# A change to a kernel

A Trainium2 kernel in raw Bass. Each change is traced through the code before it is run; then its result is given, and at the end why.

## The inputs

The reference program's inputs, by name, type and shape:

~~~text
x: float32 [8, 512, 1024]
ctx_2048: float32 [8, 512, 1024]
g_xattn: float32 [1]
g_ffn: float32 [1]
L0_xattn_Wi: float32 [3072, 16]
L0_xattn_bi: float32 [16]
L0_xattn_Wf: float32 [3072, 16]
L0_xattn_bf: float32 [16]
L0_xattn_ln_scale: float32 [1024]
L0_ffn_router_w: float32 [16, 1024]
L0_ffn_gate_w: float32 [16, 1024, 512]
L0_ffn_up_w: float32 [16, 1024, 512]
L0_ffn_down_w: float32 [16, 512, 1024]
L0_ffn_shared_gate_w: float32 [1024, 1024]
L0_ffn_shared_up_w: float32 [1024, 1024]
L0_ffn_shared_down_w: float32 [1024, 1024]
~~~

## The kernel

This version passes the check below. Parts that the changes do not touch are left out, as marked.

~~~python
from contextlib import ExitStack
import numpy as np
import concourse.bass as bass
from concourse import mybir
from concourse.alu_op_type import AluOpType as ALU
P = 128
B, S, D = 8, 512, 1024
T = B * S
NH, DH = 16, 64
NE, FE, FS = 16, 512, 1024
KD = D // P
NCH = T // P
CPB = S // P
HV = DH + 1
HG = 4
NG = NH // HG
LN_EPS, H_EPS = 1e-5, 1e-6
MIN_TILES = 2
# ... lines 19 to 21 left out
PIECES = 12
GUP = 8
# ... lines 24 to 30 left out
def ge_apart(eng, past, *waits):
    for sem, n in waits:
        ge(eng, sem, n)
    eng.sem_inc(past, 1)
class Chain:
    def __init__(self, eng, sem):
        self.eng, self.sem, self.base, self.n = eng, sem, 0, 0
# ... lines 38 to 44 left out
    def link(self, ins):
        self.step(ins)
        self.settle()
def mix_block(nc, t, keep):
    f32, f32r, i32, u32 = mybir.dt.float32, mybir.dt.float32r, mybir.dt.int32, mybir.dt.uint32
    ACT, AX = mybir.ActivationFunctionType, mybir.AxisListType
    with ExitStack() as ctx:
        def sb(name, shape, dt=f32):
            return ctx.enter_context(nc.sbuf_tensor(name, shape, dt))
        def pb(name, shape, dt=f32):
            return ctx.enter_context(nc.psum_tensor(name, shape, dt))
        def sem(name):
            return ctx.enter_context(nc.semaphore(name))
        ident = keep["ident"]
        upper = sb("upper", [P, P])
        ones = sb("ones", [P, P])
        headsel = sb("headsel", [NH, P])
        headmask = sb("headmask", [NH, KD])
        w_gate = sb("w_gate", [P, 2 * KD, 2 * NH])
        gate_bias = sb("gate_bias", [P, 1])
        fold = sb("fold", [P, 2 * NH])
        rw = sb("rw", [P, KD, 2, NE], f32r)
        lns = sb("lns", [P, D])
        gx = sb("gx", [P, 2])
# ... lines 69 to 89 stand in the diff
        st1, mv1, rs1 = sb("st1", [P, 2, 6]), sb("mv1", [P, 2]), sb("rs1", [P, 2])
        st2, mv2, rs2 = sb("st2", [P, 2, 6]), sb("mv2", [P, 2]), sb("rs2", [P, 2])
        gparts = sb("gparts", [P, P])
# ... lines 93 to 104 left out
        hot_acc = keep["hot_acc"]
# ... lines 106 to 119 left out
        p_logit = p_small[:, 456:456 + 2 * NE]
        p_rank = p_small[:, 488:488 + NE]
        past = sem("past")
        scale_in = sem("scale_in")
        const_in, table_in, scat0, scat1 = sem("const_in"), sem("table_in"), sem("scat0"), sem("scat1")
        x_in = sem("x_in")
        ct_in = [sem(f"ct_in{n}") for n in range(2)]
        cv_in = [sem(f"cv_in{n}") for n in range(2)]
# ... lines 128 to 134 stand in the diff
        w_hi_rdy, w_split = sem("w_hi_rdy"), sem("w_split")
        pool_set, dve_set, act_set = sem("pool_set"), sem("dve_set"), sem("act_set")
        dve_steps, scaled_rdy = sem("dve_steps"), sem("scaled_rdy")
        var1, rs1_rdy, q_rdy = sem("var1"), sem("rs1_rdy"), sem("q_rdy")
        q_ps, q_sb, qs_sb = sem("q_ps"), sem("q_sb"), sem("qs_sb")
        xn_ps, xh_sb, xl_sb = sem("xn_ps"), sem("xh_sb"), sem("xl_sb")
        h_ps, hh_sb, hl_sb = sem("h_ps"), sem("hh_sb"), sem("hl_sb")
        gu_ps, tanh_rdy, silu_rdy, h_rdy = sem("gu_ps"), sem("tanh_rdy"), sem("silu_rdy"), sem("h_rdy")
        y_ps, z_rdy = sem("y_ps"), sem("z_rdy")
        gates_ps, gparts_rdy, absf_rdy, lnf_rdy = sem("gates_ps"), sem("gparts_rdy"), sem("absf_rdy"), sem("lnf_rdy")
        gt_ps, neg_g_rdy, rows_rdy, cols_ps, cols_rdy = (sem("gt_ps"), sem("neg_g_rdy"), sem("rows_rdy"),
# ... lines 146 to 149 left out
        sc_ps, c_rdy, u_ps, u_rdy, ds_ps, state_rdy = (
            sem("sc_ps"), sem("c_rdy"), sem("u_ps"), sem("u_rdy"), sem("ds_ps"), sem("state_rdy"))
        cen_rdy, sq_rdy, var_rdy, hrs_rdy, o_rdy, x1_rdy = (
            sem("cen_rdy"), sem("sq_rdy"), sem("var_rdy"), sem("hrs_rdy"), sem("o_rdy"), sem("x1_rdy"))
        var2, rs2_rdy, xn_rdy = sem("var2"), sem("rs2_rdy"), sem("xn_rdy")
        lg_ps, hot_rdy, rank_ps, pos_rdy = sem("lg_ps"), sem("hot_rdy"), sem("rank_ps"), sem("pos_rdy")
# ... lines 156 to 159 left out
        xn_rows = t["xn"].rearrange("(c p) d -> c p d", p=P)
        y_spare = t["y"].rearrange("(c p) d -> c p d", p=P)[MAX_TILES - SPARE:MAX_TILES]
        s_rows = t["s_row"].rearrange("(o k) s -> o k s", o=2)
        q_flat = q[:, :, :].rearrange("p h d -> p (h d)")
        sq_flat = sq[:, :, :].rearrange("p h d -> p (h d)")
        state_flat = state[:, :, :].rearrange("p k d -> p (k d)")
# ... lines 166 to 177 stand in the diff
        def schedule(eng, chain, stages, fori):
            def turn(b, j):
                for stage, part in TURN:
                    at = j + OFFSET[stage]
                    where = (b + at // CPB, at % CPB) if at // CPB else (b, at)
                    if isinstance(where[0], int) and not 0 <= where[0] < B:
                        continue
                    if stage in stages:
                        stages[stage](int(part), *where)
            for stage, part, j in AHEAD:
                if stage in stages:
                    stages[stage](part, 0, j)
            for j in range(CPB):
                turn(0, j)
            before = chain.n if chain else 0
            with fori(1, B - 1) as b:
                if chain:
                    chain.base = (b - 1) * chain.per
                for j in range(CPB):
                    turn(b, j)
                if chain:
                    assert chain.n - before == chain.per, (chain.n - before, chain.per)
            if chain:
                chain.base = (B - 3) * chain.per
            for j in range(CPB + 3):
                turn(B - 1, j)
# ... lines 204 to 223 left out
        def tr_before(stage, part, b, j):
# ... lines 225 to 228 left out
            while True:
# ... lines 230 to 232 left out
                stage, part = tr_turn[n]
                cj = at + OFFSET[stage]
                where = (b + cj // CPB, cj % CPB) if cj // CPB else (b, cj)
                if isinstance(b, int):
                    if b * CPB + at < 0:
                        return tr_done(*tr_ahead[-1][0:2], 0, tr_ahead[-1][2])
                    if not 0 <= where[0] < B:
                        continue
                return tr_done(stage, part, *where)
        def tr_done(stage, part, b, j):
            c = b * CPB + j
            if stage == "Q":
                return q_sb, 2 * c + part - 1
# ... lines 246 to 251 stand in the diff
        @block.sync
        def _(sp):
            def stage_x(part, b, j):
                c = b * CPB + j
                ge(sp, q_rdy, c)
                sp.dma_start(x[:, :], x_rows[c]).then_inc(x_in, 16)
# ... lines 258 to 260 left out
            def stage_t(part, b, j):
                c = b * CPB + j
                ge(sp, sc_ps, NG * (c - 1))
                sp.dma_start(ctx_t[:, j % 2], t["ctx_t"][c]).then_inc(ct_in[j % 2], 16)
            def stage_r(part, b, j):
                c = b * CPB + j
                ge(sp, z_out[j % 2], 16 * (2 * b + j // 2))
                if isinstance(c, int) and c < 2:
                    sp.wait_ge(w_split, PIECES - 1 + c)
                sp.dma_start(x1[:, j % 2, :], x_rows[c]).then_inc(x1_in[j % 2], 16)
# ... lines 271 to 280 left out
            def stage_w(part, b, j):
# ... lines 282 to 288 left out
            def stage_a(part, b, j):
# ... lines 290 to 310 left out
            def stage_f(part, b, j):
                c = b * CPB + j
                if part == 1 and j > 0:
# ... lines 314 to 316 left out
                    for o in range(2):
                        sp.dma_start(qs_t[DH * o:DH * o + DH, :, :].rearrange("p k s -> p (k s)"),
                                     s_rows[o].rearrange("k s -> (k s)").partition_broadcast(DH)).then_inc(sf_in, 16)
            def stage_e(part, b, j):
                c = b * CPB + j
                if part == 2:
                    ge(sp, xn_rdy, c + 1)
                    sp.dma_start(xn_rows[c], xn[:, :]).then_inc(xn_out, 16)
            def stage_j(part, b, j):
# ... lines 326 to 331 stand in the diff
            sp.dma_start(wv_raw, gate_rows[:, 2 * KD:3 * KD, :]).then_inc(const_in, 16)
            sp.wait_ge(dve_set, 5)
            sp.dma_start(gate_bias[0:2 * NH, :], t["gate_bias"].rearrange("(n o) -> n o", o=1)).then_inc(const_in, 16)
            sp.dma_start(rw_raw, t["rw"].rearrange("(k p) n -> p k n", p=P)).then_inc(const_in, 16)
            def load_scales():
# ... lines 337 to 340 left out
                sp.dma_start(t["lists"].rearrange("(p n) o -> p (n o)", p=P),
                             sq_flat[:, 0:(NE * CAP + P) // P].bitcast(i32)).then_inc(table_in, 16)
                for n in range(SPARE - NCH):
                    sp.dma_start(y_spare[NCH + n], x_rows[n]).then_inc(fill_in, 16)
            def stage_p(part, b, j):
# ... lines 346 to 354 stand in the diff
        def _(pool):
            nc.gpsimd.memset(sq_flat[:, 0:(NE * CAP + P) // P], 0.0).then_inc(pool_set, 1)
# ... lines 357 to 365 left out
            nc.gpsimd.affine_select(out=headmask[:, :], in_=headmask[:, :], compare_op=ALU.is_ge, fill=0.0,
                                    base=0, pattern=[[-2, KD]], channel_multiplier=1).then_inc(pool_set, 1)
            pool.wait_ge(pool_set, 8)
            nc.gpsimd.affine_select(out=headmask[:, :], in_=headmask[:, :], compare_op=ALU.is_ge, fill=0.0,
                                    base=1, pattern=[[2, KD]], channel_multiplier=-1).then_inc(pool_set, 1)
            nc.gpsimd.iota(tok_all[:, :], pattern=[[P, NCH]], base=0, channel_multiplier=1).then_inc(pool_set, 1)
            nc.gpsimd.iota(iota_e[:, :], pattern=[[1, NE]], base=0, channel_multiplier=0,
                           allow_small_or_imprecise_dtypes=True).then_inc(pool_set, 1)
            def stage_l(part, b, j):
# ... lines 375 to 377 left out
            def stage_a(part, b, j):
# ... lines 379 to 393 left out
            def stage_c(part, b, j):
# ... lines 395 to 398 left out
            def stage_d(part, b, j):
                c = b * CPB + j
                if part == 1:
# ... lines 402 to 404 left out
                    nc.gpsimd.tensor_tensor(sq_flat, sq_flat, lns[:, :], ALU.mult).then_inc(scaled_rdy, 1)
            def stage_e(part, b, j):
# ... lines 407 to 410 left out
                if part == 4:
                    if isinstance(c, int) and c == 0:
                        pool.wait_ge(table_in, 16)
                    ge(pool, pos_rdy, c + 1)
                    for k, done in ((0, scat0), (1, scat1)):
                        ge_apart(pool, past, (done, 16 * c))
                        nc.gpsimd.indirect_dma_start(
# ... lines 418 to 425 stand in the diff
            nc.scalar.activation(rw[:, :, 0, :], rw_raw, ACT.Copy).then_inc(act_set, 1)
            def stage_p(part, b, j):
                if turn_is_first(b, j):
# ... lines 429 to 431 left out
                    nc.scalar.activation(lns[:, :], lns[:, :], ACT.Copy, scale=gx[:, 0:1]).then_inc(act_set, 1)
                    nc.scalar.activation(keep["tgf"][:, :], gx[:, 1:2], ACT.Copy).then_inc(act_set, 1)
            def stage_w(part, b, j):
                if part > 0 and isinstance(b, int) and b == 0 and j < 2:
                    p = 6 * j + part - 1
                    act.wait_ge(wp_in[wp_slot(p)], wp_count(p))
                    nc.scalar.activation(w_hi[:, p, :], w_slot[wp_slot(p)], ACT.Copy).then_inc(w_hi_rdy, 1)
            def stage_q(part, b, j):
# ... lines 440 to 446 left out
            def stage_f(part, b, j):
# ... lines 448 to 451 left out
            def stage_n(part, b, j):
# ... lines 453 to 458 left out
            def stage_a(part, b, j):
# ... lines 460 to 481 left out
            def stage_b(part, b, j):
# ... lines 483 to 492 left out
            def stage_c(part, b, j):
                c = b * CPB + j
                if part == 1:
# ... lines 496 to 498 left out
                    nc.scalar.activation(sq[:, :, :], uc[:, j % 2, :, 0:DH], ACT.Square).then_inc(sq_rdy, 1)
            def stage_e(part, b, j):
# ... lines 501 to 504 left out
            def stage_u(part, b, j):
                c = b * CPB + j
                act.wait_ge(gu_ps, c + 1)
                ge(act, h_ps, c)
                nc.scalar.activation(th[:, :], p_g[:, :], ACT.Tanh, scale=0.5).then_inc(tanh_rdy, 1)
            def stage_h(part, b, j):
                c = b * CPB + j
# ... lines 512 to 518 stand in the diff
            chain = Chain(dve, dve_steps)
            chain.per = DVE_PER_BATCH
            step, settle, link = chain.step, chain.settle, chain.link
            nc.vector.memset(ones[:, :], 1.0).then_inc(dve_set, 1)
            nc.vector.memset(hot_acc[:, :], 0.0).then_inc(dve_set, 1)
            for n in range(2):
                nc.vector.memset(ctx_v[:, n, :, DH:HV], 1.0).then_inc(dve_set, 1)
# ... lines 526 to 528 left out
            nc.vector.tensor_reduce(out=headsel[:, 0:1], in_=idv[:, 0, :], axis=AX.X, op=ALU.add).then_inc(dve_set, 1)
            nc.vector.tensor_reduce(out=headsel[:, DH:DH + 1], in_=idv[:, 1, :], axis=AX.X, op=ALU.add).then_inc(dve_set, 1)
            nc.vector.tensor_reduce(out=fold[:, :], in_=ident[:, :].rearrange("p (g n) -> p n g", n=2 * NH), axis=AX.X, op=ALU.add).then_inc(dve_set, 1)
# ... lines 532 to 536 left out
            nc.vector.tensor_tensor(w_gate[:, KD:2 * KD, :], w_gate[:, KD:2 * KD, :], wv_raw, ALU.add).then_inc(dve_set, 1)
# ... lines 538 to 540 left out
            def stage_w(part, b, j):
# ... lines 542 to 546 left out
            def stage_l(part, b, j):
# ... lines 548 to 554 left out
            def stage_q(part, b, j):
# ... lines 556 to 561 left out
            def stage_a(part, b, j):
# ... lines 563 to 602 left out
            def stage_f(part, b, j):
# ... lines 604 to 609 left out
            def stage_s(part, b, j):
# ... lines 611 to 613 left out
            def stage_b(part, b, j):
# ... lines 615 to 624 left out
                if part == 4 and j < CPB - 1:
# ... lines 626 to 631 left out
                    for m in range(2):
                        half = state[:, 4 * m:4 * m + 4, :].rearrange("p j d -> p (j d)")
                        dve.wait_ge(ds_ps, 2 * n + m + 1)
                        if j > 0:
                            ins = nc.vector.tensor_tensor(half, half, p_u[m][:, 0:4 * HV], ALU.add)
                        else:
                            ins = nc.vector.tensor_copy(half, p_u[m][:, 0:4 * HV])
                        ins.then_inc(state_rdy, 1)
            def stage_c(part, b, j):
# ... lines 641 to 668 left out
            def stage_e(part, b, j):
# ... lines 670 to 720 left out
            def stage_n(part, b, j):
# ... lines 722 to 727 left out
            def stage_u(part, b, j):
                c = b * CPB + j
                dve.wait_ge(tanh_rdy, c + 1)
                nc.vector.scalar_tensor_tensor(out=th[:, :], in0=th[:, :], scalar=1.0, in1=p_g[:, :],
                                               op0=ALU.add, op1=ALU.mult).then_inc(silu_rdy, 1)
                dve.wait_ge(silu_rdy, c + 1)
                nc.vector.scalar_tensor_tensor(out=th[:, :], in0=th[:, :], scalar=0.5, in1=p_up[:, :],
                                               op0=ALU.mult, op1=ALU.mult).then_inc(h_rdy, 1)
# ... lines 736 to 740 left out
            def stage_j(part, b, j):
                c = b * CPB + j
                for n, p_y in enumerate((p_g, p_up)):
                    half = slice(512 * n, 512 * n + 512)
                    if isinstance(c, int) and c == 0:
                        dve.wait_ge(act_set, 4)
                    dve.wait_ge(y_ps, 2 * c + n + 1)
# ... lines 748 to 754 stand in the diff
            dve.wait_ge(rank_ps, NCH)
            dve.wait_ge(hot_rdy, NCH)
        @block.tensor
        def _(pe):
# ... lines 759 to 768 left out
            def stage_q(part, b, j):
# ... lines 770 to 774 left out
            def stage_n(part, b, j):
# ... lines 776 to 783 left out
            def stage_a(part, b, j):
# ... lines 785 to 813 left out
            def gate_up(part, b, j):
# ... lines 815 to 828 left out
            def stage_y(part, b, j):
                c = b * CPB + j
                n, first = (part - 1) // 2, (part - 1) % 2 == 0
# ... lines 832 to 869 left out
            def stage_b(part, b, j):
# ... lines 871 to 880 left out
                if part == 4:
                    if j < CPB - 1:
                        pe.wait_ge(ks_rdy, states_done(b, j) + 1)
                        for m in range(2):
# ... lines 885 to 890 left out
                            last.then_inc(ds_ps, 1)
            def stage_e(part, b, j):
                c = b * CPB + j
                if part == 3:
                    pe.wait_ge(xl_sb, 2 * c + 2)
                    pe.wait_ge(cols_rdy, 2 * capped(c + 4, NCH))
                    pe.wait_ge(dec_sb, decays_at_router(b, j))
                    for k in range(KD):
                        for a in range(2):
                            last = nc.tensor.matmul(p_logit, xt[:, a, k, :], rw[:, k, :, :].rearrange("p a e -> p (a e)"),
                                                    start=(k == 0 and a == 0), stop=(k == KD - 1 and a == 1))
                    last.then_inc(lg_ps, 1)
                if part == 4:
                    pe.wait_ge(hot_rdy, c + 1)
# ... lines 905 to 911 stand in the diff
        part = slice(shared_half * FE, (shared_half + 1) * FE)
        return t["sg"][:, part], t["su"][:, part], t["sd"][part, :]
    return tuple(t[n][bass.ds(e, 1)].rearrange("o a b -> (o a) b") for n in ("eg", "eu", "ed"))
def weights_in(eng, stage, matrices, which, done):
    places = (stage[:, 0:GUP, 0:FE], stage[:, 0:GUP, FE:D], stage[:, GUP:PIECES, :])
    for place, matrix, sem in zip(places[which], matrices[which], done):
        eng.dma_start(place, matrix.rearrange("(k p) f -> p k f", p=P)).then_inc(sem, 16)
def ffn_block(nc, t, keep):
    f32, f32r, i32 = mybir.dt.float32, mybir.dt.float32r, mybir.dt.int32
    ACT, AX = mybir.ActivationFunctionType, mybir.AxisListType
    with ExitStack() as ctx:
        tag = "b"
        def sb(name, shape, dt=f32):
            return ctx.enter_context(nc.sbuf_tensor(f"{name}_{tag}", shape, dt))
# ... lines 926 to 934 stand in the diff
        y = sb("y", [P, D])
        base_row = sb("base_row", [P, D])
        p_x = [ctx.enter_context(nc.psum_tensor(f"p_x{n}_{tag}", [P, 4, P], f32)) for n in range(2)]
        p_g = ctx.enter_context(nc.psum_tensor(f"p_g_{tag}", [P, FE], f32))
# ... lines 939 to 960 stand in the diff
        y_ps, y_rdy, join_step, z_rdy = sem("y_ps"), sem("y_rdy"), sem("join_step"), sem("z_rdy")
        slot_now, slot_last = sb("slot_now", [P, 2], i32), sb("slot_last", [P, 2], i32)
# ... lines 963 to 972 stand in the diff
                body(i, i - 1, 0, None, False, "routed", False)
            with eng.Fori(1, NE) as e:
                begin = start(eng, e)
                body(begin, lambda: start(eng, e, 1), e, None, True, "routed", False)
                with eng.Fori(begin + 1, start(eng, e + 1)) as i:
# ... lines 978 to 985 left out
        def start(eng, e, less=0):
# ... lines 987 to 992 left out
        def _(sp):
            def load_weights(e):
                ge(sp, gu_split, GUP * e)
                weights_in(sp, stage, expert_weights(t, e, 1), slice(0, 2), (wg_in, wu_in))
                ge(sp, d_split, (PIECES - GUP) * e)
                weights_in(sp, stage, expert_weights(t, e, 1), slice(2, 3), (wd_in,))
            def store_routed(q):
                sp.wait_ge(y_rdy, 2 * q + 2)
                sp.dma_start(t["y"][bass.ds(q * P, P), :], y[:, :]).then_inc(y_out, 16)
            def load_base(c):
                ge(sp, z_rdy, c)
                sp.dma_start(base_row[:, :], base_rows[c]).then_inc(base_in, 16)
# ... lines 1005 to 1012 stand in the diff
                store_routed(i - 1)
            with sp.Fori(1, NE - 1) as e:
                store_routed(start(sp, e, 1))
                load_weights(e + 1)
                with sp.Fori(start(sp, e) + 1, start(sp, e + 1)) as i:
                    store_routed(i - 1)
            store_routed(start(sp, NE - 1, 1))
            load_weights(NE)
            with sp.Fori(start(sp, NE - 1) + 1, start(sp, NE)) as i:
                store_routed(i - 1)
            store_routed(start(sp, NE, 1))
            before = start(sp, NE)
# ... lines 1025 to 1030 stand in the diff
                load_x(c + 2)
                load_base(c)
                store_joined(c)
            for left in (4, 3, 2, 1):
                c = NCH - left
# ... lines 1036 to 1043 left out
            for n in range(2):
                half = slice(512 * n, 512 * n + 512)
                sp.wait_ge(last_z, n + 1)
                sp.dma_start(z_rows[NCH - 1][:, half], y[:, half]).then_inc(z_out, 16)
            sp.wait_ge(z_out, 16 * (NCH + 1))
        @block.gpsimd
        def _(pool):
            def rows_of(i, e, c, first):
                if c is None:
# ... lines 1053 to 1058 left out
                    pool.dma_start(idx[:, :], list_parts[bass.ds(part, 1)].rearrange("o p w -> (o p) w")
                                   ).then_inc(idx_in, 16)
                ge_apart(pool, past, (idx_in, 16 * i + 16 if c is None else 0), (xt_ps, i))
                if c is None:
                    nc.gpsimd.indirect_dma_start(
                        out=xg[:, :], out_offset=None, in_=t["xn"],
                        in_offset=bass.IndirectOffsetOnAxis(ap=idx[:, :], axis=0)).then_inc(x_in, 16)
                else:
                    pool.dma_start(xg[:, :], xn_rows[c]).then_inc(x_in, 16)
            first_tile = [0]
            list_parts = t["lists"].rearrange("(n p) w -> n p w", p=P)
# ... lines 1070 to 1075 stand in the diff
                    gather(c - 1, c)
            def gather(k, c):
# ... lines 1078 to 1086 stand in the diff
                ge_apart(pool, past, (slot_step, 2 * c))
                for m, (r, done) in enumerate(places):
                    nc.gpsimd.indirect_dma_start(
                        out=r, out_offset=None, in_=t["y"],
                        in_offset=bass.IndirectOffsetOnAxis(ap=slot[:, m:m + 1], axis=0)).then_inc(done, 16)
# ... lines 1092 to 1096 left out
        def _(act):
            def split_gu(i, e):
                act.wait_ge(wg_in, 16 * e + 16)
                act.wait_ge(wu_in, 16 * e + 16)
                ge(act, gu_ps, i)
                for p in range(GUP):
                    nc.scalar.activation(w_hi[:, p, :], stage[:, p, :], ACT.Copy).then_inc(gu_hi, 1)
            def split_d(i, e, prev):
                act.wait_ge(wd_in, 16 * e + 16)
                if prev:
                    act.wait_ge(y_ps, 2 * i)
                for p in range(GUP, PIECES):
                    nc.scalar.activation(w_hi[:, p, :], stage[:, p, :], ACT.Copy).then_inc(d_hi, 1)
            def h_high(i):
                act.wait_ge(ht_ps, i)
                nc.scalar.activation(ht_hi[:, :, :], p_h[:, :, :], ACT.Copy).then_inc(ht_hi_rdy, 1)
            def x_high(i):
                act.wait_ge(xt_ps, i + 1)
                for n in range(2):
                    nc.scalar.activation(xt_hi[:, 4 * n:4 * n + 4, :], p_x[n][:, :, :], ACT.Copy).then_inc(xt_hi_rdy, 1)
            def y_left(q):
                ge(act, y_out, 16 * q)
                act.wait_ge(y_ps, 2 * q + 1)
                nc.scalar.activation(y[:, 0:512], p_y[0][:, :], ACT.Copy).then_inc(y_rdy, 1)
            def y_right(q):
# ... lines 1122 to 1128 stand in the diff
                if not (isinstance(i, int) and i < 2) and (c is None or isinstance(c, int) and c < 2):
                    y_right(q)
                if prev:
                    h_high(i)
                act.wait_ge(gu_ps, i + 1)
# ... lines 1134 to 1143 left out
        def _(dve):
            def split(p, sem_hi, n_hi, sem_lo):
                dve.wait_ge(sem_hi, n_hi)
                nc.vector.tensor_tensor(w_lo[:, p, :], stage[:, p, :], w_hi[:, p, :].bitcast(f32), ALU.subtract
                                        ).then_inc(sem_lo, 1)
            def split_gu(i, e):
# ... lines 1150 to 1156 stand in the diff
                    split(p, d_hi, (PIECES - GUP) * e + (p - GUP + 1), d_split)
            def h_low(i):
                dve.wait_ge(ht_hi_rdy, i)
                nc.vector.tensor_tensor(ht_lo[:, :, :], p_h[:, :, :], ht_hi[:, :, :].bitcast(f32), ALU.subtract
                                        ).then_inc(ht_rdy, 1)
            def x_low(i):
                for n in range(2):
                    dve.wait_ge(xt_hi_rdy, 2 * i + (n + 1))
                    nc.vector.tensor_tensor(xt_lo[:, 4 * n:4 * n + 4, :], p_x[n][:, :, :],
                                            xt_hi[:, 4 * n:4 * n + 4, :].bitcast(f32), ALU.subtract).then_inc(xt_rdy, 1)
            def silu_up(i):
                dve.wait_ge(tanh_rdy, i + 1)
                nc.vector.scalar_tensor_tensor(out=sg[:, :], in0=th[:, :], scalar=1.0, in1=p_g[:, :],
                                               op0=ALU.add, op1=ALU.mult).then_inc(silu_step, 1)
                dve.wait_ge(silu_step, i + 1)
                nc.vector.scalar_tensor_tensor(out=h[:, :], in0=sg[:, :], scalar=0.5, in1=p_up[:, :],
                                               op0=ALU.mult, op1=ALU.mult).then_inc(h_rdy, 1)
# ... lines 1174 to 1180 stand in the diff
                nc.vector.tensor_scalar(near, near, keep["wts"][:, bass.ds(2 * k, 1)], None, ALU.mult
                                        ).then_inc(join_step, 1)
                dve.wait_ge(*((last_in[1], 16) if final else (r1_in, 16 * c)))
                dve.wait_ge(join_step, 4 * k + 1)
                nc.vector.scalar_tensor_tensor(out=near, in0=far, scalar=keep["wts"][:, bass.ds(2 * k + 1, 1)],
                                               in1=near, op0=ALU.mult, op1=ALU.add).then_inc(join_step, 1)
                dve.wait_ge(join_step, 4 * k + 2)
                if isinstance(c, int) and c == 1:
                    dve.wait_ge(y_out, 16 * q)
                ge(dve, z_out, 16 * k)
                for n in range(2):
                    half = slice(512 * n, 512 * n + 512)
                    dve.wait_ge(y_ps, 2 * q + (n + 1))
                    nc.vector.tensor_tensor(near[:, half], p_y[n][:, :], near[:, half], ALU.add).then_inc(join_step, 1)
# ... lines 1195 to 1199 left out
                if not final:
                    last.then_inc(z_rdy, 1)
            def tables():
                steps = [0]
                def link(ins):
# ... lines 1205 to 1228 stand in the diff
                if first:
                    split_gu(i, e)
                if prev:
                    h_low(i)
                silu_up(i)
                if not last:
                    x_low(i + 1)
                if prev == "shared":
# ... lines 1237 to 1246 stand in the diff
        def _(pe):
            trio = ((xt_hi, w_hi), (xt_lo, w_hi), (xt_hi, w_lo))
            def turn_x(i, c):
                if c is None or isinstance(c, int) and c == 0:
                    pe.wait_ge(x_in, 16 * i + 16)
# ... lines 1252 to 1272 left out
            def body(i, q, e, c, first, prev, last):
                ge(pe, h_rdy, i)
                for k in range(KD):
                    if k % 4 == 0:
                        pe.wait_ge(xt_rdy, 2 * i + (k // 4 + 1))
                    pe.wait_ge(gu_split, GUP * e + (k + 1))
# ... lines 1279 to 1284 left out
                mm.then_inc(gu_ps, 1)
                if not last:
                    turn_x(i + 1, c)
                if prev:
                    down(i, e - 1 if first else e)
# ... lines 1290 to 1297 stand in the diff
    f32 = mybir.dt.float32
    with ExitStack() as ctx:
        shapes = {"ident": [P, P], "iota_e": [P, NE], "hot_acc": [P, NE], "tgf": [P, 1],
# ... lines 1301 to 1306 stand in the diff
    import numpy as _np
    import concourse.bacc as _bacc
    from concourse import mybir as _mybir
    from concourse.bass_utils import run_bass_kernel_spmd as _run
    a = {k: _np.asarray(v) for k, v in inputs.items()}
    ctx = a["ctx_2048"].reshape(T, D)
# ... lines 1313 to 1330 left out
    f32, i32 = _mybir.dt.float32, _mybir.dt.int32
# ... lines 1332 to 1344 left out
~~~

## The check

Each version is built for the chip and then run in the instruction-level simulator with its race detector on. The run must end, and the outputs must be finite and agree with the reference within bounds. A version can fail by a data race, a semaphore race, a deadlock, NaN or inf, wrong values, a read of memory that it has not written, or a refusal by the build. The simulator fills memory that was never written with NaN and refuses most reads of bytes that still belong to an earlier tile.

## Change 1, to the kernel above

~~~diff
--- before.py
+++ after.py
@@ -69,21 +69,22 @@
         iota_e = keep["iota_e"]
         tok_all = sb("tok_all", [P, NCH], i32)
         mhalf = sb("mhalf", [P, NH])
-        w_hi, w_lo = sb("w_hi", [P, PIECES, D], f32r), sb("w_lo", [P, PIECES, D], f32r)
-        x = sb("x", [P, D])
-        ctx_t = sb("ctx_t", [P, 2, KD, P])
+        w_hi, w_lo = keep["w_hi"], keep["w_lo"]
+        stage = keep["stage"]
+        ctx_t = stage[:, 0:2, :].rearrange("p n (k s) -> p n k s", k=KD)
+        q_t = stage[:, 2:4, :].rearrange("p n (k s) -> p n k s", k=KD)
+        gbd = stage[:, 4:6, :].rearrange("p n (h s) -> p (n h) s", s=P)
+        ks = stage[:, 6, :].rearrange("p (h d) -> p h d", h=NH)
+        qs_t = stage[:, 7, :].rearrange("p (k s) -> p k s", k=KD)
+        cmat = stage[:, 8, :].rearrange("p (n g s) -> p n g s", n=2, g=HG)
+        q = stage[:, 9, :].rearrange("p (h d) -> p h d", h=NH)
+        x = stage[:, 10, :]
+        sq = stage[:, 11, :].rearrange("p (h d) -> p h d", h=NH)
         ctx_v = sb("ctx_v", [P, 2, NH, HV])
-        q = sb("q", [P, NH, DH])
-        q_t = sb("q_t", [P, 2, KD, P])
-        qs_t = sb("qs_t", [P, KD, P])
-        gbd = sb("gbd", [P, NH, P])
-        ks = sb("ks", [P, NH, DH])
-        cmat = sb("cmat", [P, 2, HG, P])
         uc = sb("uc", [P, 2, NH, HV])
         state = sb("state", [P, KD, HV])
-        sq = sb("sq", [P, NH, DH])
-        x1 = sb("x1", [P, 2, D])
-        xn = sb("xn", [P, D])
+        x1 = keep["x1"]
+        xn = keep["xn"]
         xt = sb("xt", [P, 2, KD, P], f32r)
         ht = sb("ht", [P, 2, FE // P, P], f32r)
         th = sb("th", [P, FE])
@@ -128,7 +129,11 @@
         g_out, s_out, sf_in, sx_rdy = sem("g_out"), sem("s_out"), sem("sf_in"), sem("sx_rdy")
         gb_in = [sem(f"gb_in{n}") for n in range(2)]
         x1_in = [sem(f"x1_in{n}") for n in range(2)]
-        z_out = [sem(f"z_out{n}") for n in range(2)]
+        z_out = keep["mid_out"]
+        w0_in = keep["w0_in"]
+        cnt_ps, cnt_step = sem("cnt_ps"), sem("cnt_step")
+        idx, idx_in, row0_in = keep["idx"], keep["idx0_in"], keep["row0_in"]
+        gu0_hi, gu0_split = keep["gu0_hi"], keep["gu0_split"]
         xn_out = sem("xn_out")
         fill_in = sem("fill_in")
         wp_in = [sem(f"wp_in{n}") for n in range(SLOTS)]
@@ -166,12 +171,13 @@
         wv_raw = state_flat[:, 0:2 * NH * KD].rearrange("p (k n) -> p k n", k=KD)
         rw_raw = state_flat[:, 2 * NH * KD:2 * NH * KD + NE * KD].rearrange("p (k n) -> p k n", k=KD)
         w_slot = (x1[:, 0, :], x1[:, 1, :], xn[:, :], uc[:, 1, :, :].rearrange("p h d -> p (h d)")[:, 0:D])
-        TURN = ("U1", "K7", "K8", "A2", "D1", "H1", "B0", "A3", "P1", "E1", "Y1", "A4", "E2", "A1", "B1", "Y2", "B2",
-                "Y3", "W1", "F1", "A5", "T1", "J1", "Y4", "N1", "B3", "A6", "L1", "W2", "A7", "N2", "G1", "W3", "W4",
-                "R1", "F2", "A9", "A8", "S1", "B4", "Q1", "E3", "G2", "Q2", "G3", "G4", "G5", "G6", "C1", "F3", "C2",
-                "W5", "X1", "E4", "Q3", "W6")
+        TURN = ("V1", "U1", "K7", "K8", "A2", "D1", "H1", "O1", "B0", "A3", "P1", "E1", "Y1", "A4", "E2", "A1", "B1",
+                "Y2", "B2", "Y3", "W1", "F1", "A5", "T1", "J1", "Y4", "N1", "B3", "A6", "L1", "W2", "A7", "N2", "G1",
+                "W3", "W4", "R1", "F2", "A9", "A8", "S1", "B4", "Q1", "E3", "G2", "Q2", "G3", "G4", "G5", "G6", "C1",
+                "F3", "C2", "W5", "X1", "E4", "Q3", "W6", "Z1")
         OFFSET = {"X": 3, "L": 2, "Q": 2, "T": 2, "A": 1, "S": 1, "F": 1, "B": 0, "W": 0, "C": -1, "R": -1,
-                  "D": -2, "E": -2, "N": -2, "G": -2, "P": 0, "K": -3, "U": -3, "H": -3, "Y": -3, "J": -3}
+                  "D": -2, "E": -2, "N": -2, "G": -2, "P": 0, "K": -3, "U": -3, "H": -3, "Y": -3, "J": -3,
+                  "V": -1, "Z": -2, "O": -3}
         AHEAD = (("T", 1, 0), ("L", 1, 0), ("Q", 1, 0), ("Q", 2, 0), ("Q", 3, 0), ("X", 1, 1), ("A", 1, 0),
                  ("T", 1, 1), ("W", 0, 0), ("A", 2, 0), ("A", 3, 0), ("A", 4, 0), ("A", 5, 0), ("A", 7, 0), ("L", 1, 1),
                  ("Q", 1, 1), ("Q", 2, 1), ("Q", 3, 1), ("X", 1, 2), ("A", 8, 0), ("A", 9, 0))
@@ -246,6 +252,8 @@
             if stage == "N":
                 return xl_sb, 2 * c + part
             return hl_sb, c + 1
+        def is_last(b, j):
+            return isinstance(b, int) and b * CPB + j == NCH - 1
         def turn_is_first(b, j):
             return isinstance(b, int) and b == 0 and j == 0
         block = ctx.enter_context(nc.Block())
@@ -326,6 +334,20 @@
                 c = b * CPB + j
                 ge(sp, z_rdy, c + 1)
                 sp.dma_start(z_rows[c], x1[:, j % 2, :]).then_inc(z_out[j % 2], 16)
+            def stage_v(part, b, j):
+                if is_last(b, j):
+                    sp.wait_ge(gates_ps, NCH)
+                    sp.wait_ge(sc_ps, NG * NCH)
+                    sp.wait_ge(c_rdy, NG * NCH)
+                    sp.wait_ge(qs_sb, (CPB - 1) * B)
+                    sp.wait_ge(u_ps, NG * NCH)
+                    sp.wait_ge(ds_ps, 2 * (CPB - 1) * B)
+                    weights_in(sp, stage, expert_weights(t, 0), slice(0, 2), w0_in[0:2])
+            def stage_z(part, b, j):
+                if is_last(b, j):
+                    sp.wait_ge(q_ps, 2 * NCH)
+                    sp.wait_ge(x1_rdy, NCH)
+                    weights_in(sp, stage, expert_weights(t, 0), slice(2, 3), w0_in[2:3])
             gate_rows = t["w_gate"].rearrange("(k p) n -> p k n", p=P)
             sp.dma_start(x[:, :], x_rows[0]).then_inc(x_in, 16)
             sp.dma_start(w_gate[:, :, :], gate_rows[:, 0:2 * KD, :]).then_inc(const_in, 16)
@@ -346,9 +368,7 @@
                 if turn_is_first(b, j):
                     load_scales()
             schedule(sp, None, {"P": stage_p, "X": stage_x, "T": stage_t, "R": stage_r, "W": stage_w, "A": stage_a, "D": stage_d,
-                                "F": stage_f, "E": stage_e, "J": stage_j}, sp.Fori)
-            for n in range(2):
-                sp.wait_ge(z_out[n], 16 * NCH // 2)
+                                "F": stage_f, "E": stage_e, "J": stage_j, "V": stage_v, "Z": stage_z}, sp.Fori)
             sp.wait_ge(xn_out, 16 * NCH)
             sp.wait_ge(fill_in, 16 * SPARE)
         @block.gpsimd
@@ -418,8 +438,12 @@
                             out=t["lists"], out_offset=bass.IndirectOffsetOnAxis(ap=posi[:, j % 2, k:k + 1], axis=0),
                             in_=tok[:, j % 2:j % 2 + 1], in_offset=None).then_inc(done, 16)
             schedule(pool, None, {"L": stage_l, "A": stage_a, "C": stage_c, "D": stage_d, "E": stage_e}, pool.Fori)
-            pool.wait_ge(scat0, 16 * NCH)
-            pool.wait_ge(scat1, 16 * NCH)
+            ge_apart(pool, past, (scat0, 16 * NCH), (scat1, 16 * NCH))
+            pool.dma_start(idx[:, :], t["lists"][0:P, :]).then_inc(idx_in, 16)
+            ge_apart(pool, past, (idx_in, 16), (xn_out, 16 * NCH), (xn_ps, 2 * NCH))
+            nc.gpsimd.indirect_dma_start(
+                out=xn[:, :], out_offset=None, in_=t["xn"],
+                in_offset=bass.IndirectOffsetOnAxis(ap=idx[:, :], axis=0)).then_inc(row0_in, 16)
         @block.scalar
         def _(act):
             act.wait_ge(const_in, 64)
@@ -512,7 +536,14 @@
                 act.wait_ge(h_ps, c + 1)
                 ge(act, y_ps, 2 * c)
                 nc.scalar.activation(ht[:, 0, :, :], p_tr[:, :, :], ACT.Copy).then_inc(hh_sb, 1)
-            schedule(act, None, {"P": stage_p, "W": stage_w, "Q": stage_q, "F": stage_f, "N": stage_n, "A": stage_a, "B": stage_b, "C": stage_c, "E": stage_e,
+            def stage_o(part, b, j):
+                if is_last(b, j):
+                    act.wait_ge(gu_ps, NCH)
+                    for n in range(2):
+                        act.wait_ge(w0_in[n], 16)
+                    for p in range(GUP):
+                        nc.scalar.activation(w_hi[:, p, :], stage[:, p, :], ACT.Copy).then_inc(gu0_hi, 1)
+            schedule(act, None, {"O": stage_o, "P": stage_p, "W": stage_w, "Q": stage_q, "F": stage_f, "N": stage_n, "A": stage_a, "B": stage_b, "C": stage_c, "E": stage_e,
                                  "U": stage_u, "H": stage_h}, act.Fori)
         @block.vector
         def _(dve):
@@ -748,7 +779,35 @@
                     last = nc.vector.scalar_tensor_tensor(out=x1[:, j % 2, half], in0=p_y[:, :], scalar=tgf[:, 0:1],
                                                           in1=x1[:, j % 2, half], op0=ALU.mult, op1=ALU.add)
                 last.then_inc(z_rdy, 1)
-            schedule(dve, chain, {"W": stage_w, "L": stage_l, "Q": stage_q, "A": stage_a, "S": stage_s, "B": stage_b,
+            def stage_o(part, b, j):
+                if is_last(b, j):
+                    dve.wait_ge(gu_ps, NCH)
+                    for p in range(GUP // 2):
+                        dve.wait_ge(gu0_hi, p + 1)
+                        nc.vector.tensor_tensor(w_lo[:, p, :], stage[:, p, :], w_hi[:, p, :].bitcast(f32), ALU.subtract
+                                                ).then_inc(gu0_split, 1)
+            def stage_z(part, b, j):
+                if not is_last(b, j):
+                    return
+                one_e, cnt_f, starts = gparts[:, 0:NE], gparts[:, NE:2 * NE], gparts[:, 2 * NE:3 * NE + 1]
+                cnt_i, starts_i = gparts[:, 4 * NE:5 * NE].bitcast(i32), keep["starts_i"]
+                steps = [0]
+                def count(ins):
+                    ins.then_inc(cnt_step, 1)
+                    steps[0] += 1
+                    dve.wait_ge(cnt_step, steps[0])
+                dve.wait_ge(gt_ps, NCH)
+                count(nc.vector.memset(one_e, 1.0))
+                count(nc.vector.memset(starts[:, 0:1], 0.0))
+                dve.wait_ge(cnt_ps, 1)
+                count(nc.vector.tensor_scalar(cnt_i, p_logit[:, 0:NE], float(P - 1), None, ALU.add))
+                count(nc.vector.tensor_scalar(cnt_i, cnt_i, 7, None, ALU.arith_shift_right))
+                count(nc.vector.tensor_scalar(cnt_f, cnt_i, float(MIN_TILES), None, ALU.max))
+                count(nc.vector.tensor_scalar(cnt_f[:, 0:1], cnt_f[:, 0:1], float(MIN_TILES + 1), None, ALU.max))
+                count(nc.vector.tensor_tensor_scan(starts[:, 1:NE + 1], one_e, cnt_f, 0.0, ALU.mult, ALU.add))
+                count(nc.vector.tensor_copy(starts_i[:, 0, :], starts))
+                count(nc.vector.tensor_scalar(starts_i[:, 1, :], starts, -1.0, None, ALU.add))
+            schedule(dve, chain, {"O": stage_o, "Z": stage_z, "W": stage_w, "L": stage_l, "Q": stage_q, "A": stage_a, "S": stage_s, "B": stage_b,
                                   "F": stage_f, "C": stage_c, "D": stage_d, "E": stage_e, "N": stage_n, "U": stage_u, "H": stage_h,
                                   "J": stage_j}, dve.Fori)
             settle()
@@ -905,7 +964,11 @@
                     nc.tensor.matmul(p_rank, upper[:, :], hot[:, 2, :], start=True, stop=False)
                     nc.tensor.matmul(p_rank, ones[:, :], hot_acc[:, :], start=False, stop=True
                                      ).then_inc(rank_ps, 1)
-            schedule(pe, None, {"Q": stage_q, "N": stage_n, "A": stage_a, "B": stage_b, "E": stage_e, "G": gate_up, "K": gate_up,
+            def stage_z(part, b, j):
+                if is_last(b, j):
+                    pe.wait_ge(pos_rdy, NCH)
+                    nc.tensor.matmul(p_logit[:, 0:NE], ones[:, :], hot_acc[:, :], start=True, stop=True).then_inc(cnt_ps, 1)
+            schedule(pe, None, {"Z": stage_z, "Q": stage_q, "N": stage_n, "A": stage_a, "B": stage_b, "E": stage_e, "G": gate_up, "K": gate_up,
                                 "H": stage_h, "Y": stage_y}, pe.Fori)
 def expert_weights(t, e, shared_half=0):
     if isinstance(e, int) and e == NE:
@@ -926,9 +989,7 @@
         def sem(name):
             return ctx.enter_context(nc.semaphore(f"{name}_{tag}"))
         ident, tgf = keep["ident"], keep["tgf"]
-        stage = sb("stage", [P, PIECES, D])
-        w_hi, w_lo = sb("w_hi", [P, PIECES, D], f32r), sb("w_lo", [P, PIECES, D], f32r)
-        xg = sb("xg", [P, D])
+        stage, w_hi, w_lo, xg = keep["stage"], keep["w_hi"], keep["w_lo"], keep["xn"]
         xt_hi, xt_lo = sb("xt_hi", [P, KD, P], f32r), sb("xt_lo", [P, KD, P], f32r)
         th, sg, h = sb("th", [P, FE]), sb("sg", [P, FE]), sb("h", [P, FE])
         ht_hi, ht_lo = sb("ht_hi", [P, FE // P, P], f32r), sb("ht_lo", [P, FE // P, P], f32r)
@@ -939,22 +1000,17 @@
         p_up = ctx.enter_context(nc.psum_tensor(f"p_up_{tag}", [P, FE], f32))
         p_h = ctx.enter_context(nc.psum_tensor(f"p_h_{tag}", [P, FE // P, P], f32))
         p_y = [ctx.enter_context(nc.psum_tensor(f"p_y{n}_{tag}", [P, 512], f32)) for n in range(2)]
-        r0, r1 = sb("r0", [P, D]), sb("r1", [P, D])
-        idx = sb("idx", [P, 1], i32)
-        cnt_i = sb("cnt_i", [P, NE], i32)
-        cnt_f = sb("cnt_f", [P, 2, NE])
-        one_e = sb("one_e", [P, NE])
-        starts = sb("starts", [P, NE + 1])
-        starts_i = sb("starts_i", [P, 2, NE + 1], i32)
+        r0, r1 = keep["x1"][:, 0, :], keep["x1"][:, 1, :]
+        idx, starts_i = keep["idx"], keep["starts_i"]
+        first_row = sb("first_row", [P, NE])
         hot = sb("hot", [P, 2 * NCH, NE])
         slot_f, slot_i = sb("slot_f", [P, 2 * NCH]), sb("slot_i", [P, 2 * NCH], i32)
-        ones = sb("ones", [P, P])
         past = sem("past")
-        wg_in, wu_in, wd_in = sem("wg_in"), sem("wu_in"), sem("wd_in")
+        wg_in, wu_in, wd_in = keep["w0_in"]
         xs_in = sem("xs_in")
-        x_in, idx_in, base_in, y_out, z_out, r0_in, r1_in = (
-            sem("x_in"), sem("idx_in"), sem("base_in"), sem("y_out"), sem("z_out"), sem("r0_in"), sem("r1_in"))
-        gu_hi, gu_split, d_hi, d_split = sem("gu_hi"), sem("gu_split"), sem("d_hi"), sem("d_split")
+        x_in, idx_in, mid_out = keep["row0_in"], keep["idx0_in"], keep["mid_out"]
+        base_in, y_out, z_out, r0_in, r1_in = sem("base_in"), sem("y_out"), sem("z_out"), sem("r0_in"), sem("r1_in")
+        gu_hi, gu_split, d_hi, d_split = keep["gu0_hi"], keep["gu0_split"], sem("d_hi"), sem("d_split")
         xt_ps, xt_hi_rdy, xt_rdy = sem("xt_ps"), sem("xt_hi_rdy"), sem("xt_rdy")
         gu_ps, tanh_rdy, silu_step, h_rdy = sem("gu_ps"), sem("tanh_rdy"), sem("silu_step"), sem("h_rdy")
         ht_ps, ht_hi_rdy, ht_rdy = sem("ht_ps"), sem("ht_hi_rdy"), sem("ht_rdy")
@@ -963,10 +1019,8 @@
         last_r, last_base = (stage[:, 0, :], stage[:, 1, :]), stage[:, 2, :]
         last_in, last_base_in = (sem("last_r0_in"), sem("last_r1_in")), sem("last_base_in")
         last_z = sem("last_z")
-        tab_step, tab_rdy, slots_rdy, slot_step = sem("tab_step"), sem("tab_rdy"), sem("slots_rdy"), sem("slot_step")
-        cnt_go, cnt_ps = sem("cnt_go"), sem("cnt_ps")
+        tab_step, slots_rdy, slot_step = sem("tab_step"), sem("slots_rdy"), sem("slot_step")
         def tiles(eng, body, finish):
-            eng.wait_ge(tab_rdy, 1)
             body(0, None, 0, None, True, None, False)
             body(1, 0, 0, None, False, "routed", False)
             with eng.Fori(2, start(eng, 1)) as i:
@@ -1005,8 +1059,6 @@
             def store_joined(c):
                 sp.wait_ge(z_rdy, c)
                 sp.dma_start(z_rows[c - 1], y[:, :]).then_inc(z_out, 16)
-            load_weights(0)
-            sp.wait_ge(tab_rdy, 1)
             load_weights(1)
             store_routed(0)
             with sp.Fori(2, start(sp, 1)) as i:
@@ -1025,6 +1077,8 @@
             def load_x(c):
                 sp.wait_ge(xt_ps, before + c)
                 sp.dma_start(xg[:, :], xn_rows[c]).then_inc(xs_in, 16)
+            for n in range(2):
+                sp.wait_ge(mid_out[n], 16 * NCH // 2)
             load_base(0)
             load_x(2)
             with sp.Fori(1, NCH - 4) as c:
@@ -1070,6 +1124,8 @@
             def body(i, q, e, c, first, prev, last):
                 if first:
                     first_tile[0] = i
+                if isinstance(i, int) and i == 0:
+                    return
                 if c is None or isinstance(c, int) and c < 2:
                     rows_of(i, e, c, first)
                 if prev == "shared":
@@ -1078,9 +1134,11 @@
                 if isinstance(c, int) and c == 1:
                     own = start(pool, NE)
                     pool.wait_ge(y_out, 16 * own)
+                    for n in range(2):
+                        pool.wait_ge(mid_out[n], 16 * NCH // 2)
                     pool.wait_ge(slots_rdy, 1)
                 ge_apart(pool, past, (z_rdy, k))
-                fetch(k, c, slot_now, ((r0[:, :], r0_in), (r1[:, :], r1_in)))
+                fetch(k, c, slot_now, ((r0, r0_in), (r1, r1_in)))
             def fetch(k, c, slot, places):
                 for m in range(2):
                     nc.gpsimd.tensor_copy(slot[:, m:m + 1], slot_i[:, bass.ds(2 * k + m, 1)]).then_inc(slot_step, 1)
@@ -1122,7 +1180,7 @@
                 act.wait_ge(y_ps, 2 * q)
                 nc.scalar.activation(y[:, 512:D], p_y[1][:, :], ACT.Copy).then_inc(y_rdy, 1)
             def body(i, q, e, c, first, prev, last):
-                if first:
+                if first and not (isinstance(i, int) and i == 0):
                     split_gu(i, e)
                 if callable(q):
                     q = q()
@@ -1150,7 +1208,7 @@
                 dve.wait_ge(wg_in, 16 * e + 16)
                 dve.wait_ge(wu_in, 16 * e + 16)
                 ge(dve, gu_ps, i)
-                for p in range(GUP):
+                for p in range(GUP // 2 if isinstance(i, int) and i == 0 else 0, GUP):
                     split(p, gu_hi, GUP * e + (p + 1), gu_split)
             def split_d(e):
                 for p in range(GUP, PIECES):
@@ -1174,7 +1232,7 @@
             def join(q, c):
                 k = c - 1
                 final = isinstance(c, int) and c == NCH
-                near, far = last_r if final else (r0[:, :], r1[:, :])
+                near, far = last_r if final else (r0, r1)
                 base = last_base if final else base_row[:, :]
                 dve.wait_ge(*((last_base_in, 16) if final else (base_in, 16 * c)))
                 dve.wait_ge(*((last_in[0], 16) if final else (r0_in, 16 * c)))
@@ -1205,24 +1263,11 @@
                     ins.then_inc(tab_step, 1)
                     steps[0] += 1
                     dve.wait_ge(tab_step, steps[0])
-                link(nc.vector.memset(ones[:, :], 1.0))
-                link(nc.vector.memset(one_e[:, :], 1.0))
-                link(nc.vector.memset(starts[:, 0:1], 0.0))
-                nc.vector.memset(xg[:, 0:1], 0.0).then_inc(cnt_go, 1)
-                dve.wait_ge(cnt_ps, 1)
-                link(nc.vector.tensor_scalar(cnt_i[:, :], p_y[0][:, 0:NE], float(P - 1), None, ALU.add))
-                link(nc.vector.tensor_scalar(cnt_i[:, :], cnt_i[:, :], 7, None, ALU.arith_shift_right))
-                link(nc.vector.tensor_scalar(cnt_f[:, 0, :], cnt_i[:, :], float(MIN_TILES), None, ALU.max))
-                link(nc.vector.tensor_scalar(cnt_f[:, 0, 0:1], cnt_f[:, 0, 0:1], float(MIN_TILES + 1), None, ALU.max))
-                link(nc.vector.tensor_tensor_scan(starts[:, 1:NE + 1], one_e[:, :], cnt_f[:, 0, :], 0.0, ALU.mult, ALU.add))
-                link(nc.vector.tensor_copy(starts_i[:, 0, :], starts[:, :]))
-                link(nc.vector.tensor_scalar(starts_i[:, 1, :], starts[:, :], -1.0, None, ALU.add))
-                nc.vector.memset(xg[:, 0:1], 0.0).then_inc(tab_rdy, 1)
-                link(nc.vector.tensor_scalar(cnt_f[:, 1, :], starts[:, 0:NE], float(P), None, ALU.mult))
+                link(nc.vector.tensor_scalar(first_row[:, :], starts_i[:, 0, 0:NE], float(P), None, ALU.mult))
                 link(nc.vector.tensor_tensor(hot[:, :, :], keep["iota_e"][:, None, :].to_broadcast([P, 2 * NCH, NE]),
                                              keep["eidx"][:, :, None].to_broadcast([P, 2 * NCH, NE]), ALU.is_equal))
                 link(nc.vector.tensor_tensor(hot[:, :, :], hot[:, :, :],
-                                             cnt_f[:, 1, None, :].to_broadcast([P, 2 * NCH, NE]), ALU.mult))
+                                             first_row[:, None, :].to_broadcast([P, 2 * NCH, NE]), ALU.mult))
                 link(nc.vector.tensor_reduce(out=slot_f[:, :], in_=hot[:, :, :], axis=AX.X, op=ALU.add))
                 nc.vector.tensor_tensor(slot_i[:, :], slot_f[:, :], keep["rank"][:, :], ALU.add).then_inc(slots_rdy, 1)
             def body(i, q, e, c, first, prev, last):
@@ -1237,10 +1282,11 @@
                     join(q, c)
                 if first:
                     split_d(e)
+                if isinstance(i, int) and i == 1:
+                    tables()
             def finish(i, q, e, c):
                 h_low(i)
                 join(q, c)
-            tables()
             x_low(0)
             tiles(dve, body, finish)
         @block.tensor
@@ -1290,8 +1336,6 @@
             def finish(i, q, e, c):
                 turn_h(i)
                 down(i, e)
-            pe.wait_ge(cnt_go, 1)
-            nc.tensor.matmul(p_y[0][:, 0:NE], ones[:, :], keep["hot_acc"][:, :], start=True, stop=True).then_inc(cnt_ps, 1)
             turn_x(0, None)
             tiles(pe, body, finish)
 def build(nc, t):
@@ -1301,6 +1345,14 @@
                   "eidx": [P, 2 * NCH], "rank": [P, 2 * NCH], "wts": [P, 2 * NCH]}
         t["s_row"] = nc.dram_tensor("mid_s_row", (NH, P), f32, kind="Internal").ap()
         keep = {n: ctx.enter_context(nc.sbuf_tensor(n, s, f32)) for n, s in shapes.items()}
+        f32r, i32 = mybir.dt.float32r, mybir.dt.int32
+        for n, s, dt in (("stage", [P, PIECES, D], f32), ("w_hi", [P, PIECES, D], f32r), ("w_lo", [P, PIECES, D], f32r),
+                         ("xn", [P, D], f32), ("x1", [P, 2, D], f32), ("idx", [P, 1], i32), ("starts_i", [P, 2, NE + 1], i32)):
+            keep[n] = ctx.enter_context(nc.sbuf_tensor(n, s, dt))
+        for n in ("idx0_in", "row0_in", "gu0_hi", "gu0_split"):
+            keep[n] = ctx.enter_context(nc.semaphore(n))
+        keep["w0_in"] = [ctx.enter_context(nc.semaphore(n)) for n in ("wg_in", "wu_in", "wd_in")]
+        keep["mid_out"] = [ctx.enter_context(nc.semaphore(f"mid_out{n}")) for n in range(2)]
         mix_block(nc, t, keep)
         ffn_block(nc, t, keep)
 def kernel(**inputs):
~~~

### Trace

1. Hunks in order.
- Mix buffers: ctx_t, q_t, gbd, ks, qs_t, cmat, q, x and sq become views of keep["stage"] pieces 0 to 11. w_hi, w_lo, x1 and xn come from keep.
- Semaphores: z_out becomes mid_out. w0_in, cnt_ps, cnt_step, idx0_in, row0_in, gu0_hi and gu0_split are new.
- TURN gains V1, O1 and Z1, with offsets -1, -3 and -2.
- is_last is new.
- SP: stages V and Z load expert 0's weights, and the end waits on z_out go.
- Pool: the tail loads idx and gathers tile 0 into xn.
- ACT and DVE: stage O splits w_hi 0..7 and w_lo 0..3.
- DVE and PE: stage Z counts tiles into starts_i.
- FFN: xg = xn and r0, r1 = x1 halves; the first load, first gather, first ACT split, tab_rdy and cnt_go are removed; mid_out waits are added; tables() moves into body 1.
- build: allocates the kept tensors and semaphores.

2. Views. ctx_t is pieces 0-1 (2·8·128 = 2048 elements), q_t 2-3, and gbd 4-5, where (n h) = 2·8 = 16 heads of 128 at uniform stride. ks is 6, qs_t 7, cmat 8 (2·4·128 = 1024), q 9, x 10, sq 11. They are disjoint, and all are f32 as before. The removed tensors sum to 4+8+4+8+4+8+4+4+4 = 48 KiB, exactly stage's 12·4 KiB. Mix grows only by idx (4 B) and starts_i (2·17·4 = 136 B), plus any padding. FFN swaps equal sizes and loses ones. No space concern follows from these numbers.

3. When does V run? In the last batch, turn j has V at j-1, so c=31 comes in turn 4, at the head of the turn. B for chunk 31 (offset 0) ran in turn 3, and A, F and S in turn 2. Could SP block something that its own waits need? V waits for gates, scores, c, qs, u and ds, which are work of stages A, F and B. Their DMAs (T, F, A) were issued by turn 3 at the latest. Of SP's turn 4 DMAs, R 31, E2 for 30 and J for 29 serve later stages. No cycle.

4. Do V's waits cover pieces 0 to 7? Gate and up fill [0:8, 0:512] and [0:8, 512:1024]. ctx_t and q_t are read by gates (gates_ps 32) and scores (sc_ps 4·32 = 128). q_t and qs_t are used to form the scaled query (qs_sb 3·8 = 24, since F acts only for j>0). gbd goes into the score product (c_rdy 128). ks is read by the state product: `last.then_inc(ds_ps, 1)` inside the loop over m, for j<3, gives 2·3·8 = 48, as waited. u_ps 128 covers the products from qs_t and cmat. The bodies of A, F and B are left out, so the per-stage increments of c_rdy and qs_sb cannot be checked; the waits name each consumer.

5. Z on SP, turn 5, end of turn, pieces 8 to 11. cmat was closed by u_ps in V. q goes to PE transposes: q_ps 64, two per chunk. x feeds q, so it is older than q_ps. sq is squared by ACT in C, multiplied by Pool in D (scaled_rdy), then joined into x1: x1_rdy 32. Is sq scratch after x1_rdy? The printed lines show st2, mv2 and rs2 for the second norm, with no such use. The full body of DVE's E is left out.

6. O, turn 6, after K8 and H1. ACT waits gu_ps 32: every gate/up matmul of the shared half has finished reading w_hi and w_lo 0..7. The down product uses 8..11, which O does not touch. ACT also waits 16 on both weight semaphores, the full count. DVE follows gu0_hi p+1 for p 0..3, so its read of stage has transitive order behind the DMA. PE's Y for chunk 31 needs hl_sb from H1, ahead of O on DVE. No circular wait.

7. Counts across blocks. gu_hi arrives at 8. In FFN, ACT skips `split_gu` at i=0. DVE runs p 4..7 waiting gu_hi 5..8; gu_split goes 4 to 8. PE waits k+1 up to 8. For e=1, ACT takes gu_hi to 16 and DVE waits 9..16. `load_weights(1)` waits gu_split 8 before raising wg_in and wu_in beyond 16, after DVE's waits of 16; ACT waited in mix. Down: wd_in 16 from mix Z, then d_split 4 before the next load. These add up.

8. Pool's tail. It waits scat0 and scat1 at 512, so the lists are complete; the table fill was awaited at c=0. idx loads rows 0..127, expert 0's first tile; idx_in 16 precedes the gather. xn is overwritten after xn_out 512 (all stores landed, so the DRAM source is complete too) and xn_ps 64, two per chunk as `2*c + part` suggests. FFN Pool returns at i=0; at i=1 it waits idx_in 32 and xt_ps 1. PE's `turn_x(0)` waits x_in 16, which is row0_in. The x_in increments run 16·(i+1) as before. Whether idx is reloaded only after the first gather read it depends on left-out lines of rows_of; row0_in counts that gather just as x_in did.

9. Removed z_out waits. The last z stores may still read x1 and write z_rows after mix. Each parity has 16 stores: 256. SP waits both before `load_base(0)`, so the base rows have landed. Pool waits both before the first gather into r0 and r1 at c=1. Does anything else write x1 sooner in FFN? DVE's join waits r0_in first. Closed.

10. Z count. hot_acc is multiplied by ones into p_logit[:, 0:16] after pos_rdy 32. DVE has read logits and rank by then, and between E4 and Z1 only Q3 and W6 sit, both out of range or idle in the last turns, so DVE does not touch that bank while PE writes. DVE then waits cnt_ps 1. Is hot_acc's last addition before pos_rdy? The old count ran after the whole block; the ordering now rests on left-out lines of DVE's E, so it stays a risk.

11. Count arithmetic. gparts columns: one_e 0-15, cnt_f 16-31, starts 32-48, cnt_i 64-79, no overlap. PE's reads of gparts end at gt_ps 32. Every step waits for its predecessor through cnt_step, which answers the Trainium skill's warning that a Vector read after a Vector write needs a semaphore. One PSUM input is read as fp32; outputs are SBUF. The operations and immediates are the former ones.

12. starts_i replaces starts as input of first_row: int32 in, fp32 out, values far below 2^24. Its last write is awaited inside mix, so registers read it after the block. tables() at i=1 sets slots_rdy, and Pool needs it only at c=1 of the shared part, after many tiles. p_y[0] is no longer borrowed for counting, and xg's dummy memsets go with cnt_go and tab_rdy.

13. Chain count: stage O and Z on DVE do not use link or step, and act only for the last chunk in the static tail, so `chain.per` holds. The name `stage` in mix could be rebound only by left-out code in mix_block's own body, such as a loop near tr_turn; printed loops use it locally inside functions.

14. Weighing. Every overlay has a named wait behind it, and every kept semaphore continues at the right number. The riskiest access is PE's read of hot_acc in Z, resting on `pe.wait_ge(pos_rdy, NCH)`; next is the SP load over sq, closed by `sp.wait_ge(x1_rdy, NCH)`. No failure follows from the printed lines. The forecast is a pass; if it fails, a data race is likeliest.

Verdict before the run: it passes the check (chance of passing: 77 in 100).

### Result

The version passed the check.

## Why change 1 passed

A near version failed with a data race:

~~~text
RaceCondition: Single-core race (core 0)
WRITE(first_row_b) without proper synchronization with prior op READ(x1) that updates mid_out1 to 256, but this WRITE only waited on mid_out1 >= 240. The prior op is SDMA packets on HWDGE queue of SP (qSPDynamicHW) engines 0,1,2,3,4,5,6,7,8,9,10,11,12,13,14,15 (#448 on engine 0).
Prior Instruction I-631 :  SP DMACopy wait:S[z_rdy]>=32 out=[dt.float32@mid_z_set+4063232:[[1024, 128], [1, 1024]]] in=[dt.float32@x1_set+1024:[[2048, 128], [1, 1024]]] queue=qSPDynamicHW mode=Copy oob_is_err=True cce_op=AluOpType.bypass single_packet=False ant_dge_precooked=True  update:S[mid_out1]+=16
[cut]
~~~

From that version to this one:

~~~diff
--- before.py
+++ after.py
@@ -84,5 +84,5 @@
         uc = sb("uc", [P, 2, NH, HV])
         state = sb("state", [P, KD, HV])
-        x1 = sb("x1", [P, 2, D])
+        x1 = keep["x1"]
         xn = keep["xn"]
         xt = sb("xt", [P, 2, KD, P], f32r)
@@ -1001,5 +1001,5 @@
         p_h = ctx.enter_context(nc.psum_tensor(f"p_h_{tag}", [P, FE // P, P], f32))
         p_y = [ctx.enter_context(nc.psum_tensor(f"p_y{n}_{tag}", [P, 512], f32)) for n in range(2)]
-        r0, r1 = sb("r0", [P, D]), sb("r1", [P, D])
+        r0, r1 = keep["x1"][:, 0, :], keep["x1"][:, 1, :]
         idx, starts_i = keep["idx"], keep["starts_i"]
         first_row = sb("first_row", [P, NE])
@@ -1135,7 +1135,9 @@
                     own = start(pool, NE)
                     pool.wait_ge(y_out, 16 * own)
+                    for n in range(2):
+                        pool.wait_ge(mid_out[n], 16 * NCH // 2)
                     pool.wait_ge(slots_rdy, 1)
                 ge_apart(pool, past, (z_rdy, k))
-                fetch(k, c, slot_now, ((r0[:, :], r0_in), (r1[:, :], r1_in)))
+                fetch(k, c, slot_now, ((r0, r0_in), (r1, r1_in)))
             def fetch(k, c, slot, places):
                 for m in range(2):
@@ -1231,5 +1233,5 @@
                 k = c - 1
                 final = isinstance(c, int) and c == NCH
-                near, far = last_r if final else (r0[:, :], r1[:, :])
+                near, far = last_r if final else (r0, r1)
                 base = last_base if final else base_row[:, :]
                 dve.wait_ge(*((last_base_in, 16) if final else (base_in, 16 * c)))
@@ -1346,5 +1348,5 @@
         f32r, i32 = mybir.dt.float32r, mybir.dt.int32
         for n, s, dt in (("stage", [P, PIECES, D], f32), ("w_hi", [P, PIECES, D], f32r), ("w_lo", [P, PIECES, D], f32r),
-                         ("xn", [P, D], f32), ("idx", [P, 1], i32), ("starts_i", [P, 2, NE + 1], i32)):
+                         ("xn", [P, D], f32), ("x1", [P, 2, D], f32), ("idx", [P, 1], i32), ("starts_i", [P, 2, NE + 1], i32)):
             keep[n] = ctx.enter_context(nc.sbuf_tensor(n, s, dt))
         for n in ("idx0_in", "row0_in", "gu0_hi", "gu0_split"):
~~~

The riskiest spot is x1 at the seam between the blocks. The mix block no longer waits for its last z stores, so `sp.dma_start(z_rows[c], x1[:, j % 2, :])` may still be reading x1 when the FFN block starts.

In the near version x1 was `sb("x1", [P, 2, D])`, local to the mix block. Its bytes were released there, and the FFN block's `first_row` landed on them. The message names that pair. I-631 stores from `x1_set+1024` to offset 4063232 = 31·128·1024, chunk 31. It raises mid_out1 to 256, while the write of `first_row_b` was ordered only behind 240. That value equals stage R's `16 * (2 * b + j // 2)` at b=7, j=3; that the ordering came from there is likely. The near version had no mid_out wait on DVE's path to `tables()`.

The passing version allocates x1 in `keep`, so no FFN tensor gets its bytes except the deliberate aliases r0 and r1. Their first write is Pool's gather at c=1, behind `pool.wait_ge(mid_out[n], 16 * NCH // 2)`, 256 for each parity.

The deciding rule is the message's: a compute write over bytes a DMA reads must be ordered after that DMA's completion, here mid_out1 at 256. The Trainium skill's DMA page agrees that only the full increment shows the transfer is done.

The trace in hindsight. The forecast was right. Step 9 decided it: the last stores may outlive the mix block, each parity counts 16 stores or 256, and Pool waits for both before gathering into r0 and r1. It asked only who writes x1 by name. That a local x1 would have handed its bytes to another FFN tensor, the near version's fault, was not said, and step 14 ranked hot_acc and sq higher.



Steps 4, 5, 8 and 10 rested partly on left-out bodies (A, F, B, DVE's E, rows_of), and step 13 on a guess about an unseen loop. The pass settles those doubts for the checker, not for the chip.

To carry over. When a block's closing wait on DMA stores is removed, check both the named later writers of the source buffer and its allocation scope: a buffer released at block end can be reused by an unrelated tensor while the stores still read it.
